# A change to a kernel

A Trainium2 kernel in Tile for eight cores. Each change is traced through the code before it is run; then its result is given, and at the end why.

## The inputs

From the reference program:

~~~python
kernel_name = 'mk_adj_resnorm_d2_adj_128_1c81bb'
~~~

The reference program's inputs, by name, type and shape, before any split over the cores:

~~~text
x: bfloat16 [2708, 128]
adj: bfloat16 [2708, 2708]
L0_gnn_msg_w: bfloat16 [128, 256]
L0_gnn_msg_b: bfloat16 [128]
L0_gnn_upd_w: bfloat16 [128, 256]
L0_gnn_upd_b: bfloat16 [128]
L0_gnn_ln_w: bfloat16 [128]
L0_gnn_ln_b: bfloat16 [128]
L1_gnn_Wq: bfloat16 [128, 128]
L1_gnn_bq: bfloat16 [128]
L1_gnn_Wk: bfloat16 [128, 128]
L1_gnn_bk: bfloat16 [128]
L1_gnn_Wv: bfloat16 [128, 128]
L1_gnn_bv: bfloat16 [128]
L1_gnn_Ws: bfloat16 [128, 128]
L1_gnn_bs: bfloat16 [128]
L1_gnn_Wb: bfloat16 [384, 1]
~~~

## The kernel

This version passes the check below. Parts that the changes do not touch are left out, as marked.

~~~python
import contextlib
import numpy as np
import ml_dtypes
import concourse.bass as bass
import concourse.tile as tile
from concourse import mybir
BF = mybir.dt.bfloat16
F32 = mybir.dt.float32
U16 = mybir.dt.uint16
I16 = mybir.dt.int16
I32 = mybir.dt.int32
U8 = mybir.dt.uint8
A = mybir.AluOpType
AX = mybir.AxisListType
ACT = mybir.ActivationFunctionType
N = 2708
D = 128
NC = 8
R = 339
P = 113
T = 3
LAST = N - R
DUP = 7 * R - LAST
COLS = NC * R
SEG = 170
NSEG = 16
K = 24
NE = 8
E = NE * 128
ECAP = 1020
LMAX = 60.0
H, C = 4, 32
def input_shard_spec():
    return {}
def kernel(tc, ins, outs):
    nc = tc.nc
# ... lines 37 to 68 left out
    with contextlib.ExitStack() as es:
        cpool = es.enter_context(tc.sbuf_pool(name="cpool", bufs=1))
# ... lines 71 to 74 left out
        def small():
            return ps_s.tile([128, 512], F32, name="ps_small")
        def big():
            return ps_b.tile([128, 512], F32, name="ps_big")
        def acc():
            return ps_a.tile([128, 512], F32, name="ps_acc")
        keyb = [cpool.tile([128, N], F32, name=f"key{t}") for t in range(2)]
        key = [keyb[t % 2][0:P] for t in range(T)]
        wide = cpool.tile([128, N], F32, name="wide")
        iotae = cpool.tile([P, E], I16, name="iotae")
        pexp = cpool.tile([128, 1], F32, name="pexp")
        CH = [(0, 4 * SEG), (4 * SEG, 8 * SEG), (8 * SEG, N)]
        def key_cols(t, c0, c1):
            lo = key[t][:].bitcast(U16).rearrange("p (c two) -> p c two", two=2)[:, :, 0]
            nc.gpsimd.iota(lo[:, c0:c1], pattern=[[1, c1 - c0]], base=c0 + (DUP if c0 >= 7 * R else 0), channel_multiplier=0)
        for c0, c1 in ((0, 4 * SEG), (4 * SEG, 8 * SEG), (8 * SEG, 7 * R), (7 * R, N)):
            key_cols(0, c0, c1)
# ... lines 92 to 95 left out
        adjb = [cpool.tile([128, N], BF, name=f"adj{t}") for t in range(T)]
        adjt = [a[0:P] for a in adjb]
        cbf = cpool.tile([128, cw], BF, name="cbf")
        xall = cpool.tile([P, NC, T, D], BF, name="xall")
        xo = cpool.tile([P, T, D], BF, name="xo")
        own = cpool.tile([P, T], F32, name="own")
        wmu = cpool.tile([128, 2, 256], BF, name="wmu")
        eidx = cpool.tile([128, NE], F32, name="eidx")
        w1 = cpool.tile([128, 5, 128], BF, name="w1")
        brow = cpool.tile([128, 7, 128], BF, name="brow")
        nc.vector.memset(brow[:], 0.0)
        bcol = cpool.tile([128, 3], BF, name="bcol")
        bc = cpool.tile([P, 5, 128], BF, name="bc")
# ... lines 109 to 141 left out
        def at(when, fn, *args):
            steps.append((when, len(steps), fn, args))
        def emit():
            for _, _, fn, args in sorted(steps, key=lambda e: e[:2]):
                fn(*args)
            steps.clear()
        V, S, G, PE = nc.vector, nc.scalar, nc.gpsimd, nc.tensor
        def lnorm_stats(src, name):
            st = wk.tile([P, nc.vector.BN_STATS_DIM], F32, name=name + "_st")
            mv = wk.tile([P, nc.vector.BN_AGGR_DIM], F32, name=name + "_mv")
            rs = wk.tile([P, 1], F32, name=name + "_rs")
            nc.vector.bn_stats(out=st[:], in_=src)
            nc.vector.bn_aggr(out=mv[:], in_=st[:])
            nc.gpsimd.tensor_scalar(out=rs[:], in0=mv[:, 1:2], scalar1=1e-5, scalar2=None, op0=A.add)
            nc.gpsimd.tensor_tensor(out=rs[:], in0=rs[:], in1=pexp[0:P], op=A.pow)
            return mv, rs
        fj = cpool.tile([P, N], BF, name="fj")
        cneg = cpool.tile([128, 2], F32, name="cneg")
        nc.vector.memset(cneg[:, 1:2], -LMAX)
        x1T = cpool.tile([128, T, 128], BF, name="x1T")
        nc.vector.memset(x1T[:, :, P:128], 0.0)
        lflag = cpool.tile([H, 1], BF, name="lflag")
        M = [cpool.tile([P, E], BF, name=f"M{t}") for t in range(T)]
        MT = [cpool.tile([128, NE, P], BF, name=f"MT{t}") for t in range(T)]
        MTa = [cpool.tile([128, NE, P], BF, name=f"MTa{t}") for t in range(T)]
        idxl = [cpool.tile([128, NE * 8], U16, name=f"idxl{t}") for t in range(T)]
        aii = [cpool.tile([P, 1], F32, name=f"aii{t}") for t in range(T)]
        dia = [cpool.tile([P, P], BF, name=f"dia{t}") for t in range(T)]
        W = 3 * K + 3
        tab = [cpool.tile([P, W], BF, name=f"tab{t}") for t in range(T)]
        rid = cpool.tile([P, 1], F32, name="rid")
# ... lines 173 to 175 left out
        cand = [cpool.tile([P, NSEG * 8], F32, name=f"cand{t}") for t in range(T)]
        deg = cpool.tile([P, T], F32, name="deg")
        ncap = cpool.tile([P, T], F32, name="ncap")
        sel = [cpool.tile([128, NE, 3], BF, name=f"sel{t}") for t in range(T)]
        selb = [cpool.tile([128, NE, W], BF, name=f"selb{t}") for t in range(T)]
        top = [cpool.tile([P, K], F32, name=f"top{t}") for t in range(T)]
        def halves(a, ty):
            return a[:].bitcast(ty).rearrange("p (k two) -> p k two", two=2)
        def key_copy(t, c0, c1, eng=S):
            (S.copy if eng is S else eng.tensor_copy)(out=halves(key[t], BF)[:, c0:c1, 1], in_=adjt[t][:, c0:c1])
        def seg_max(t, s):
            V.max(out=cand[t][:, 8 * s:8 * s + 8], in_=key[t][:, s * SEG:min(N, (s + 1) * SEG)])
        cnd = [cpool.tile([P, NSEG * 8], F32, name=f"cnd{t}") for t in range(T)]
        off = [cpool.tile([P, 2], F32, name=f"off{t}") for t in range(T)]
        dist = [cpool.tile([P, E], BF, name=f"dist{t}") for t in range(2)]
        po_t, kb_t, ohk_t, prod_t, rhs_t, pi_t, pq_t = {}, {}, {}, {}, {}, {}, {}
        def edge_chain(t, w):
            val = halves(top[t], BF)[:, :, 1]
            def c_cnd():
                V.scalar_tensor_tensor(out=cnd[t][:], in0=halves(cand[t], U16)[:, :, 0], scalar=own[:, t:t + 1], in1=cand[t][:], op0=A.not_equal, op1=A.mult)
            def c_max(k):
                V.max(out=top[t][:, 8 * k:8 * k + 8], in_=cnd[t][:])
            def c_rep(k):
                V.match_replace(out=cnd[t][:], in_to_replace=top[t][:, 8 * k:8 * k + 8], in_values=cnd[t][:], imm_value=0.0)
            def c_deg():
                vj = wk.tile([P, K], F32, name="vj")
                V.tensor_scalar(out=vj[:], in0=val, scalar1=0.0, scalar2=0.0, op0=A.is_gt, op1=A.add, accum_out=deg[:, t:t + 1])
            def c_degb():
                degb = po_t[t, 0] = wk.tile([P, 1], BF, name="degb")
                V.tensor_copy(out=degb[:], in_=deg[:, t:t + 1])
            def c_pre():
                degb = po_t[t, 0]
                po = po_t[t] = small()
                PE.matmul(po[0:P, 1:2], lhsT=cv["nsum"][0:P, 0:P], rhs=degb[:], start=True, stop=True)
                PE.matmul(po[0:P, 0:1], lhsT=cv["tri"][0:P, 0:P], rhs=degb[:], start=True, stop=True)
            def c_tab():
                b8 = top[t][:].bitcast(U8).rearrange("p (k four) -> p four k", four=4)
                G.tensor_copy(out=tab[t][:, 0:2 * K].rearrange("p (b k) -> p b k", b=2), in_=b8[:, 0:2, :])
                G.tensor_copy(out=tab[t][:, 2 * K:3 * K], in_=val)
            def c_off():
                V.tensor_copy(out=off[t][:], in_=po_t[t][0:P, 0:2])
            def c_off16():
                off16 = wk.tile([P, 1], U16, name="off16")
                V.tensor_copy(out=off16[:], in_=off[t][:, 0:1])
                V.tensor_copy(out=tab[t][:, 3 * K:3 * K + 2], in_=off16[:].bitcast(U8))
            def c_dist(h):
                S.activation(out=dist[t % 2][:, h * 512:(h + 1) * 512], in_=iotae[:, h * 512:(h + 1) * 512], func=ACT.Abs, bias=off[t][:, 1:2])
            def c_m(h):
                V.tensor_scalar(out=M[t][:, h * 512:(h + 1) * 512], in0=dist[t % 2][:, h * 512:(h + 1) * 512], scalar1=deg[:, t:t + 1], scalar2=None, op0=A.is_lt)
            def c_sel(h):
                pq = big()
                for i in range(4):
                    j = 4 * h + i
                    PE.matmul(pq[:, i * W:(i + 1) * W], lhsT=M[t][:, j * 128:(j + 1) * 128], rhs=tab[t][:], start=True, stop=True)
                S.copy(out=selb[t][:, 4 * h:4 * h + 4].rearrange("p a b -> p (a b)"), in_=pq[:, 0:4 * W])
            def c_kk():
                kk = kb_t[t, 0] = wk.tile([128, NE], F32, name="kk")
                V.scalar_tensor_tensor(out=kk[:], in0=selb[t][:, :, 3 * K + 1], scalar=-256.0, in1=eidx[:], op0=A.mult, op1=A.add)
            def c_kb():
                kb = kb_t[t] = wk.tile([128, NE], BF, name="kb")
                V.tensor_tensor(out=kb[:], in0=kb_t[t, 0][:], in1=selb[t][:, :, 3 * K], op=A.subtract)
            def c_ohk():
                ohk = ohk_t[t] = wk.tile([128, NE, K], BF, name="ohk")
                V.tensor_tensor(out=ohk[:], in0=cv["iotak"].unsqueeze(1).to_broadcast([128, NE, K]),
                                in1=kb_t[t][:].unsqueeze(2).to_broadcast([128, NE, K]), op=A.is_equal)
            def c_prod(b0, b1):
                if b0 == 0:
                    prod_t[t] = wk.tile([128, NE, 3, K], BF, name="prod")
                V.tensor_tensor(out=prod_t[t][:, :, b0:b1], in0=selb[t][:, :, b0 * K:b1 * K].rearrange("p i (b k) -> p i b k", b=b1 - b0),
                                in1=ohk_t[t][:].unsqueeze(2).to_broadcast([128, NE, b1 - b0, K]), op=A.mult)
            def c_sum(b0, b1):
                with nc.allow_low_precision("one nonzero term a sum"):
                    V.tensor_reduce(out=sel[t][:, :, b0:b1], in_=prod_t[t][:, :, b0:b1], axis=AX.X, op=A.add)
            def c_rhs():
                rhs2 = rhs_t[t] = wk.tile([128, 2, NE, 8], BF, name="rhs2")
                V.tensor_tensor(out=rhs2[:], in0=sel[t][:, :, 0:2].rearrange("p i b -> p b i").unsqueeze(3).to_broadcast([128, 2, NE, 8]),
                                in1=cv["maskg2"].rearrange("p (b g) -> p b g", b=2).unsqueeze(2).to_broadcast([128, 2, NE, 8]), op=A.mult)
            def c_idx():
                pi = small()
                for b in range(2):
                    PE.matmul(pi[:, 0:NE * 8], lhsT=cv["r16"], rhs=rhs_t[t][:, b].rearrange("p a b -> p (a b)"), start=(b == 0), stop=(b == 1))
                V.tensor_copy(out=idxl[t][:], in_=pi[:, 0:NE * 8])
# ... lines 258 to 282 left out
            at(w[2] + (2.4, 2.35, 2.4)[t], c_idx)
            at(w[2] + 2.7, lambda: G.indirect_copy(G0[t][:, 0:ECAP], dT[:], idxl[t][:], True))
        def mt_build(t, h):
            pt = big()[:].bitcast(BF)
            for i in range(4):
                PE.transpose(pt[:, i * 114:i * 114 + P], M[t][:, (4 * h + i) * 128:(4 * h + i + 1) * 128], ident[0:P, 0:P])
            S.copy(out=MT[t][:, 4 * h:4 * h + 4], in_=pt[:, 0:4 * 114].rearrange("k (s p) -> k s p", s=4)[:, :, 0:P])
        def mta_build(t, eng, h0, h1):
            eng.tensor_tensor(out=MTa[t][:, h0:h1], in0=MT[t][:, h0:h1], in1=sel[t][:, h0:h1, 2].unsqueeze(2).to_broadcast([128, h1 - h0, P]), op=A.mult)
        def diagonal(t):
            cdj = wk.tile([P, NSEG * 8], F32, name="cdj")
            V.scalar_tensor_tensor(out=cdj[:], in0=halves(cand[t], U16)[:, :, 0], scalar=own[:, t:t + 1], in1=halves(cand[t], BF)[:, :, 1],
                                   op0=A.is_equal, op1=A.mult, accum_out=aii[t][:])
            S.mul(out=dia[t][:], in_=ident[0:P, 0:P], mul=aii[t][:])
        NG = 4 * T
        NF = NG + 3 * T
        fl = cpool.tile([P, NF + 2 * T], F32, name="fl")
        flb = cpool.tile([P, NF + 2 * T], BF, name="flb")
        fs = cpool.tile([1, 2], F32, name="fs")
        def negatives(t, i):
            n = N // 4
            V.tensor_scalar(out=fj[:, i * n:(i + 1) * n], in0=adjt[t][:, i * n:(i + 1) * n], scalar1=0.0, scalar2=0.0, op0=A.min, op1=A.add,
                            accum_out=fl[:, 4 * t + i:4 * t + i + 1])
        def row_flags(t):
            cval = halves(cand[t], BF)[:, :, 1]
            o = NG + 3 * t
            S.activation(out=fj[:, 0:NSEG], in_=cval[:, 7::8], func=ACT.Sign, accum_out=fl[:, o:o + 1])
            S.activation(out=fj[:, 0:NSEG * 8], in_=cval, func=ACT.Sign, accum_out=fl[:, o + 1:o + 2])
            S.activation(out=fl[:, o + 2:o + 3], in_=off[t][:, 1:2], func=ACT.Relu, scale=-1.0, bias=ncap[:, t:t + 1])
            S.activation(out=fl[:, NF + t:NF + t + 1], in_=aii[t][:], func=ACT.Sign)
        def edge_caps():
            G.tensor_scalar(out=ncap[:], in0=deg[:], scalar1=-2.0 * ECAP, scalar2=None, op0=A.add)
        def core_flag():
            S.copy(out=fl[:, NF + T:NF + 2 * T], in_=deg[:])
            S.activation(out=flb[:, 0:NG], in_=fl[:, 0:NG], func=ACT.Sign, scale=-1.0)
            S.copy(out=flb[:, NG:NF + 2 * T], in_=fl[:, NG:NF + 2 * T])
            pf = small()
            PE.matmul(pf[0:1, 0:NF + 2 * T], lhsT=trii1[0:P], rhs=flb[:], start=True, stop=True)
            S.activation(out=fj[0:1, 0:2 * T], in_=pf[0:1, NF:NF + 2 * T], func=ACT.Copy, scale=-1.0, accum_out=fs[:, 0:1])
            S.activation(out=fj[0:1, 0:NF], in_=pf[0:1, 0:NF], func=ACT.Copy, accum_out=fs[:, 1:2])
            S.activation(out=yo[0:1, T * D:T * D + 1], in_=fs[:, 1:2], func=ACT.Sign, bias=fs[:, 0:1])
        G0 = [cpool.tile([128, E], BF, name=f"G0_{t}") for t in range(T)]
        for t in range(T):
            nc.vector.memset(G0[t][:, ECAP:E], 0.0)
        aggT = cpool.tile([128, T, 128], BF, name="aggT")
        nc.vector.memset(aggT[:, :, P:128], 0.0)
        x1 = cpool.tile([P, T, D], BF, name="x1")
        xb = cpool.tile([P, T, D], F32, name="xb")
        dT = cpool.tile([128, COLS], BF, name="dT")
        wT = cpool.tile([128, 4, 128], BF, name="wT")
        xoT = cpool.tile([128, T, 128], BF, name="xoT")
        nc.vector.memset(xoT[:, :, P:128], 0.0)
        s_sb = cpool.tile([P, T, D], BF, name="s_sb")
        gd = cpool.tile([P, T, D], BF, name="gd")
        def weights(w):
            pw = small()[:].bitcast(BF)
            for i in range(2):
                PE.transpose(pw[:, i * 128:(i + 1) * 128], wmu[:, w, i * 128:(i + 1) * 128], ident)
            S.copy(out=wT[:, 2 * w:2 * w + 2].rearrange("p a b -> p (a b)"), in_=pw[:, 0:256])
        def own_xT():
            px = small()[:].bitcast(BF)
            for t in range(T):
                PE.transpose(px[:, t * 114:t * 114 + P], xo[:, t, :], ident[0:P, 0:P])
            S.copy(out=xoT[:, :, 0:P], in_=px[:, 0:342].rearrange("k (t p) -> k t p", t=T)[:, :, 0:P])
        def own_s():
            psx = small()
            for t in range(T):
                o = psx[:, t * D:(t + 1) * D]
                PE.matmul(o, lhsT=xoT[:, t], rhs=wT[:, 0], start=True, stop=False)
                PE.matmul(o, lhsT=cv["row0"], rhs=brow[:, 0], start=False, stop=True)
            S.copy(out=s_sb[:].rearrange("p t d -> p (t d)"), in_=psx[0:P, 0:T * D])
        def own_d_msg():
            psd = small()
            for t in range(T):
                o = psd[:, t * D:(t + 1) * D]
                PE.matmul(o, lhsT=ident[0:P, :], rhs=s_sb[:, t], start=True, stop=False)
                PE.matmul(o, lhsT=xoT[:, t], rhs=wT[:, 1], start=False, stop=True)
            S.activation(out=gd[:].rearrange("p t d -> p (t d)"), in_=psd[0:P, 0:T * D], func=ACT.Gelu)
        xt_t = {}
        def d_xT(s):
            pt = big()[:].bitcast(BF)
            xt = xt_t[s] = wk.tile([128, 2 * T, P], BF, name="xt")
            for i in range(2 * T):
                PE.transpose(pt[:, i * 114:i * 114 + P], xall[:, s + i // T, i % T, :], ident[0:P, 0:P])
            S.copy(out=xt[:], in_=pt[:, 0:6 * 114].rearrange("k (s p) -> k s p", s=2 * T)[:, :, 0:P])
        def d_rows(s, h):
            pd = big()
            PE.matmul(pd[:, 0:R], lhsT=wT[:, 1], rhs=xt_t[s][:, h * T:(h + 1) * T], start=True, stop=True)
            S.copy(out=dT[:, (s + h) * R:(s + h + 1) * R].rearrange("k (p t) -> k t p", t=T),
                   in_=pd[:, 0:R].rearrange("k (t p) -> k t p", t=T))
        def w_prep():
            G.tensor_copy(out=w1[:, 2].rearrange("k (c h) -> k c h", h=H), in_=w1[:, 4].rearrange("k (h c) -> k c h", h=H))
            G.tensor_copy(out=brow[0:1, 4].rearrange("k (c h) -> k c h", h=H), in_=brow[0:1, 6].rearrange("k (h c) -> k c h", h=H))
        def x_bias():
            for t in range(T):
                G.tensor_tensor(out=xb[:, t], in0=xo[:, t], in1=bc[:, 1], op=A.add)
        pa_t, pm_t = {}, {}
        pp_t = {}
        def l0_pre(t, h):
            pm = pp_t[t, h] = acc() if (t, h) == (T - 1, 0) else big()
            for i in range(4):
                j = 4 * h + i
                PE.matmul(pm[:, i * D:(i + 1) * D], lhsT=M[t][:, j * 128:(j + 1) * 128], rhs=s_sb[:, t], start=(i == 0), stop=False)
        def l0_msg(t, h):
            msg = pm_t[t, h] = wk.tile([128, 4, D], BF, name=f"msg{h}")
            if (t, h) not in pp_t:
                l0_pre(t, h)
            pm = pp_t[t, h]
            for i in range(4):
                j = 4 * h + i
                PE.matmul(pm[:, i * D:(i + 1) * D], lhsT=G0[t][:, j * 128:(j + 1) * 128], rhs=ident, start=False, stop=(i == 3))
            S.activation(out=msg[:].rearrange("p a b -> p (a b)"), in_=pm[:], func=ACT.Gelu)
        def l0_agg(t, h):
            if h == 0:
                pa_t[t] = acc()
            for i in range(4):
                PE.matmul(pa_t[t][:, 0:P], lhsT=pm_t[t, h][:, i], rhs=MTa[t][:, 4 * h + i], start=(h == 0 and i == 0), stop=False)
            if h == 1:
                PE.matmul(pa_t[t][:, 0:P], lhsT=gd[:, t], rhs=dia[t][:], start=False, stop=True)
                S.copy(out=aggT[:, t, 0:P], in_=pa_t[t][:, 0:P])
        h_t = [cpool.tile([P, D], F32, name=f"h{t}") for t in range(T)]
        st_t = {}
        def u_gelu(t):
            pu = small()
            o = pu[:, 0:D]
            PE.matmul(o, lhsT=xoT[:, t], rhs=wT[:, 2], start=True, stop=False)
            PE.matmul(o, lhsT=cv["row0"], rhs=brow[:, 1], start=False, stop=False)
            PE.matmul(o, lhsT=aggT[:, t], rhs=wT[:, 3], start=False, stop=True)
            S.activation(out=h_t[t][:], in_=pu[0:P, 0:D], func=ACT.Gelu)
        def u_add(t):
            V.tensor_tensor(out=h_t[t][:], in0=h_t[t][:], in1=xo[:, t], op=A.add)
        def u_stats(t, n):
            st = st_t[t, n] = wk.tile([P, V.BN_STATS_DIM], F32, name=f"st{n}")
            V.bn_stats(out=st[:], in_=h_t[t][:])
        def u_aggr(t, n):
            mv = st_t[t, n, "mv"] = wk.tile([P, V.BN_AGGR_DIM], F32, name=f"mv{n}")
            V.bn_aggr(out=mv[:], in_=st_t[t, n][:])
        def u_rstd(t, n):
            rs = st_t[t, n, "rs"] = wk.tile([P, 1], F32, name=f"rs{n}")
            (V if t == T - 1 else G).tensor_scalar(out=rs[:], in0=st_t[t, n, "mv"][:, 1:2], scalar1=1e-5, scalar2=None, op0=A.add)
            G.tensor_tensor(out=rs[:], in0=rs[:], in1=pexp[0:P], op=A.pow)
        def u_ln1a(t):
            V.scalar_tensor_tensor(out=h_t[t][:], in0=h_t[t][:], scalar=st_t[t, 0, "mv"][:, 0:1], in1=bc[:, 0], op0=A.subtract, op1=A.mult)
        def u_ln1b(t):
            V.scalar_tensor_tensor(out=h_t[t][:], in0=h_t[t][:], scalar=st_t[t, 0, "rs"][:], in1=xb[:, t], op0=A.mult, op1=A.add)
        def u_ln2(t):
            V.tensor_scalar(out=x1[:, t], in0=h_t[t][:], scalar1=st_t[t, 1, "mv"][:, 0:1], scalar2=st_t[t, 1, "rs"][:], op0=A.subtract, op1=A.mult)
        def u_out(t):
            pt = small()[:].bitcast(BF)
            PE.transpose(pt[:, 0:P], x1[:, t], ident[0:P, 0:P])
            V.tensor_copy(out=x1T[:, t, 0:P], in_=pt[:, 0:P])
        def layer0(t, m0, m1, a0, a1, g, u, r1, r2):
            at(m0, l0_msg, t, 0)
            at(m1, l0_msg, t, 1)
            at(a0, l0_agg, t, 0)
            at(a1, l0_agg, t, 1)
            at(g, u_gelu, t)
            if u is None:
                at(r1, u_rstd, t, 0)
                at(r2, u_rstd, t, 1)
                return
            for when, fn_, a in ((u, u_add, ()), (u + .3, u_stats, (0,)), (u + .65, u_aggr, (0,)), (r1, u_rstd, (0,)), (u + .75, u_ln1a, ()),
                                 (r1 + .8, u_ln1b, ()), (r1 + 1.2, u_stats, (1,)), (r1 + 1.5, u_aggr, (1,)), (r2, u_rstd, (1,)), (r2 + .8, u_ln2, ()), (r2 + 1.2, u_out, ())):
                at(when, fn_, t, *a)
        xg = cpool.tile([128, T, NC, P], BF, name="xg")
        q = cpool.tile([P, T, D], BF, name="q")
        kvo = cpool.tile([P, T, 2 * D], BF, name="kvo")
        lii = cpool.tile([P, T, H], F32, name="lii")
        pvd = cpool.tile([P, T, D + H], BF, name="pvd")
        zb = cpool.tile([P, T], F32, name="zb")
        xrh = cpool.tile([P, T, D], F32, name="xrh")
        xs = cpool.tile([P, T, D], F32, name="xs")
        wa = cpool.tile([P, D], F32, name="wa")
        wb = cpool.tile([P, D], F32, name="wb")
        bcf = cpool.tile([128, 2], F32, name="bcf")
        kv = cpool.tile([128, COLS], F32, name="kv")
        kvb = kv[:].bitcast(BF).rearrange("k (s p t two) -> k s p t two", s=NC, t=T, two=2)
        yo = cpool.tile([P, T * D + 1], BF, name="yo")
        V.memset(yo[:, T * D:T * D + 1], 0.0)
        G1 = [cpool.tile([128, E], F32, name=f"G1_{t}") for t in range(T)]
        for t in range(T):
            nc.vector.memset(G1[t][:, ECAP:E], 0.0)
        nb = cpool.tile([128, 4], BF, name="nb")
        nn = cpool.tile([H, 4], F32, name="nn")
        ex = cpool.tile([H, 4], F32, name="ex")
        V.memset(ex[:, 0:2], 0.125)
        V.memset(ex[:, 2:4], 0.5)
        lab = [cpool.tile([128, D], F32, name=f"lab{i}") for i in range(2)]
        labb = [cpool.tile([128, D], BF, name=f"labb{i}") for i in range(2)]
        lna = cpool.tile([128, 2], F32, name="lna")
        def lb_gram():
            pw = small()
            for i in range(2):
                PE.matmul(pw[:, i * D:(i + 1) * D], lhsT=w1[:, i], rhs=w1[:, i], start=True, stop=True)
            for i in range(2):
                S.copy(out=lab[i][:], in_=pw[:, i * D:(i + 1) * D])
        def lb_mask():
            blk = headsel.unsqueeze(2).to_broadcast([128, H, C])
            for i in range(2):
                G.tensor_tensor(out=labb[i][:].rearrange("p (h c) -> p h c", h=H), in0=lab[i][:].rearrange("p (h c) -> p h c", h=H), in1=blk, op=A.mult)
                b = bcol[:, 2 - 2 * i:3 - 2 * i]
                G.tensor_tensor(out=nb[:, 2 + i:3 + i], in0=b, in1=b, op=A.mult)
        def lb_square():
            pw = small()
            for i in range(2):
                PE.matmul(pw[:, i * D:(i + 1) * D], lhsT=labb[i][:], rhs=labb[i][:], start=True, stop=True)
            for i in range(2):
                S.activation(out=lab[i][:], in_=pw[:, i * D:(i + 1) * D], func=ACT.Square, accum_out=lna[:, i:i + 1])
            S.copy(out=nb[:, 0:2], in_=lna[:])
        def lb_norm():
            pw = small()
            PE.matmul(pw[0:H, 0:4], lhsT=headsel, rhs=nb[:], start=True, stop=True)
            S.copy(out=nn[:], in_=pw[0:H, 0:4])
        def lb_bound():
            G.tensor_tensor(out=nn[:], in0=nn[:], in1=ex[:], op=A.pow)
            G.tensor_scalar(out=nn[:, 0:2], in0=nn[:, 0:2], scalar1=float(np.sqrt(D)), scalar2=None, op0=A.mult)
            G.tensor_tensor(out=nn[:, 0:2], in0=nn[:, 0:2], in1=nn[:, 2:4], op=A.add)
            G.tensor_tensor(out=nn[:, 0:1], in0=nn[:, 0:1], in1=nn[:, 1:2], op=A.mult)
        def lb_flag():
            S.activation(out=nn[:, 1:2], in_=nn[:, 0:1], func=ACT.Relu, bias=cneg[0:H, 1:2], scale=float(1.1 / np.sqrt(C)))
            S.activation(out=lflag[:], in_=nn[:, 1:2], func=ACT.Sign)
        ff = cpool.tile([1, 2], F32, name="ff")
        fi = cpool.tile([1, 1], I32, name="fi")
        def flag_count():
            pf = small()
            PE.matmul(pf[0:1, 0:NC], lhsT=trii1[0:P], rhs=yg12[:, :, 2 * D], start=True, stop=True)
            PE.matmul(pf[0:1, NC:NC + 1], lhsT=trii1[0:H], rhs=lflag[:], start=True, stop=True)
            S.activation(out=fj[0:1, 0:NC + 1], in_=pf[0:1, 0:NC + 1], func=ACT.Copy, accum_out=ff[:, 0:1])
            G.tensor_copy(out=fi[:], in_=ff[:, 0:1])
        def dense_path():
            sp = cpool
            blk = sp.tile([128, C, H], F32, name="sl_blk")
            nc.vector.tensor_copy(out=blk[:], in_=headsel.unsqueeze(1).to_broadcast([128, C, H]))
            mean = sp.tile([128, 128], F32, name="sl_mean")
            nc.vector.memset(mean[:], 1.0 / D)
            cols = sp.tile([128, 8], BF, name="sl_cols")
            for i, n in enumerate(["L0_gnn_msg_b", "L0_gnn_upd_b", "L0_gnn_ln_w", "L0_gnn_ln_b", "L1_gnn_bq", "L1_gnn_bk", "L1_gnn_bv", "L1_gnn_bs"]):
                nc.sync.dma_start(out=cols[:, i:i + 1], in_=ins[n][:].unsqueeze(1))
            wbc = sp.tile([128, 3], BF, name="sl_wbc")
            nc.sync.dma_start(out=wbc[:], in_=ins["L1_gnn_Wb"][:, :].rearrange("(a k) o -> k (a o)", a=3))
            cf = sp.tile([128, 8], F32, name="sl_cf")
            nc.vector.tensor_copy(out=cf[:], in_=cols[:])
            gw = sp.tile([128, 2], F32, name="sl_gw")
            nc.vector.tensor_tensor(out=gw[:, 0:1], in0=wbc[:, 0:1], in1=wbc[:, 2:3], op=A.add)
            nc.vector.tensor_tensor(out=gw[:, 1:2], in0=wbc[:, 1:2], in1=wbc[:, 2:3], op=A.subtract)
            x1t, ab, dn = adjb
            kT, vT = keyb[0][:].bitcast(BF)[:, 0:N], keyb[0][:].bitcast(BF)[:, N:2 * N]
            big_a, big_b = keyb[1], wide
            xc = sp.tile([128, 1], BF, name="sl_xc")
            cs = sp.tile([128, 16], F32, name="sl_cs")
            cb = sp.tile([128, 2], BF, name="sl_cb")
            qb = sp.tile([128, 128], BF, name="sl_qb")
            V = nc.vector
            nc.vector.tensor_copy(out=dn[:, 0:7 * R], in_=dT[:, 0:7 * R])
            nc.vector.tensor_copy(out=dn[:, 7 * R:N], in_=dT[:, 7 * R + DUP:COLS])
            def col_norm(dst, src, tmp):
                pn = small()
                nc.tensor.matmul(pn[:, 0:1], lhsT=mean[:], rhs=src, start=True, stop=True)
                V.tensor_tensor(out=tmp[:, 0:1], in0=src, in1=pn[:, 0:1], op=A.subtract)
                V.tensor_tensor(out=tmp[:, 1:2], in0=tmp[:, 0:1], in1=tmp[:, 0:1], op=A.mult)
                nc.tensor.matmul(pn[:, 1:2], lhsT=mean[:], rhs=tmp[:, 1:2], start=True, stop=True)
                V.tensor_scalar(out=tmp[:, 1:2], in0=pn[:, 1:2], scalar1=1e-5, scalar2=None, op0=A.add)
                nc.gpsimd.tensor_tensor(out=tmp[:, 1:2], in0=tmp[:, 1:2], in1=pexp[:], op=A.pow)
                V.tensor_tensor(out=dst, in0=tmp[:, 0:1], in1=tmp[:, 1:2], op=A.mult)
            with tc.For_i(0, N, 1) as i:
# ... lines 548 to 551 left out
                V.tensor_tensor(out=cs[:, 0:1], in0=pu[:, 0:1], in1=cf[:, 0:1], op=A.add)
                nc.scalar.activation(out=big_a[:], in_=dn[:], func=ACT.Gelu, bias=cs[:, 0:1])
                V.scalar_tensor_tensor(out=big_b[:], in0=big_a[:], scalar=1.0, in1=ab[:], op0=A.mult, op1=A.mult, accum_out=cs[:, 1:2])
                V.tensor_copy(out=cb[:, 0:1], in_=cs[:, 1:2])
                nc.tensor.matmul(pu[:, 1:2], lhsT=wT[:, 2], rhs=xc[:], start=True, stop=False)
                nc.tensor.matmul(pu[:, 1:2], lhsT=wT[:, 3], rhs=cb[:, 0:1], start=False, stop=True)
                nc.scalar.activation(out=cs[:, 2:3], in_=pu[:, 1:2], func=ACT.Gelu, bias=cf[:, 1:2])
                V.tensor_tensor(out=cs[:, 2:3], in0=cs[:, 2:3], in1=xc[:], op=A.add)
                col_norm(cs[:, 3:4], cs[:, 2:3], cs[:, 4:6])
# ... lines 561 to 563 left out
            for c0 in range(0, N, 512):
                c1 = min(N, c0 + 512)
                for j, (dst, w) in enumerate(((kT, w1[:, 1]), (vT, w1[:, 2]))):
                    pk = big()
                    nc.tensor.matmul(pk[:, 0:c1 - c0], lhsT=w, rhs=x1t[:, c0:c1], start=True, stop=True)
                    V.tensor_scalar(out=dst[:, c0:c1], in0=pk[:, 0:c1 - c0], scalar1=bcf[:, j:j + 1], scalar2=None, op0=A.add)
            with tc.For_i(0, N, 1) as i:
# ... lines 571 to 581 left out
                    pk = big()
                    nc.tensor.matmul(pk[:, 0:c1 - c0], lhsT=qb[:], rhs=kT[:, c0:c1], start=True, stop=True)
                    V.tensor_tensor(out=big_a[:, c0:c1], in0=pk[:, 0:c1 - c0], in1=big_b[:, c0:c1], op=A.add)
                V.tensor_reduce(out=cs[:, 2:3], in_=big_a[:], axis=AX.X, op=A.max)
                V.tensor_scalar(out=big_a[:], in0=big_a[:], scalar1=cs[:, 2:3], scalar2=None, op0=A.subtract)
                nc.scalar.activation(out=big_a[:], in_=big_a[:], func=ACT.Exp)
                V.scalar_tensor_tensor(out=big_b[:], in0=ab[:], scalar=0.0, in1=big_a[:], op0=A.not_equal, op1=A.mult, accum_out=cs[:, 3:4])
                V.scalar_tensor_tensor(out=big_a[:], in0=big_b[:], scalar=1.0, in1=vT[:], op0=A.mult, op1=A.mult, accum_out=cs[:, 4:5])
                V.tensor_scalar(out=cs[:, 3:4], in0=cs[:, 3:4], scalar1=1e-30, scalar2=None, op0=A.max)
                V.reciprocal(out=cs[:, 3:4], in_=cs[:, 3:4])
                V.tensor_tensor(out=cs[:, 4:5], in0=cs[:, 4:5], in1=cs[:, 3:4], op=A.mult)
                V.tensor_tensor(out=cs[:, 5:6], in0=cs[:, 4:5], in1=gw[:, 0:1], op=A.mult)
                V.scalar_tensor_tensor(out=cs[:, 5:6], in0=cs[:, 1:2], scalar=gw[:, 1:2], in1=cs[:, 5:6], op0=A.mult, op1=A.add)
                nc.tensor.matmul(pu[:, 2:3], lhsT=mean[:], rhs=cs[:, 5:6], start=True, stop=True)
                nc.scalar.activation(out=cs[:, 7:8], in_=pu[:, 2:3], func=ACT.Tanh, scale=0.5 * D)
                V.tensor_scalar(out=cs[:, 7:8], in0=cs[:, 7:8], scalar1=0.5, scalar2=0.5, op0=A.mult, op1=A.add)
                V.tensor_tensor(out=cs[:, 8:9], in0=cs[:, 1:2], in1=cs[:, 4:5], op=A.subtract)
                V.tensor_scalar(out=cs[:, 8:9], in0=cs[:, 8:9], scalar1=cs[:, 7:8], scalar2=cs[:, 4:5], op0=A.mult, op1=A.add)
                V.tensor_tensor(out=cs[:, 8:9], in0=cs[:, 8:9], in1=xc[:], op=A.add)
                col_norm(cb[:, 1:2], cs[:, 8:9], cs[:, 9:11])
                nc.sync.dma_start(out=out[bass.ds(i, 1), :].rearrange("o c -> c o"), in_=cb[:, 1:2])
        def own_proj(t):
            pq = small()
            PE.matmul(pq[:], lhsT=cv["row0"], rhs=brow[:, 2:6], start=True, stop=False)
            PE.matmul(pq[:], lhsT=x1T[:, t], rhs=w1[:, 0:4], start=False, stop=True)
            S.mul(out=q[:, t], in_=pq[0:P, 0:D], mul=float(1.0 / np.sqrt(np.float32(C))))
            S.copy(out=kvo[:, t], in_=pq[0:P, D:3 * D])
            S.mul(out=xrh[:, t], in_=pq[0:P, 3 * D:4 * D], mul=0.5)
        def own_xs(t, eng):
            eng.tensor_tensor(out=xs[:, t], in0=xrh[:, t], in1=x1[:, t], op=A.add)
        pd_t = [cpool.tile([P, 1], F32, name=f"pd{t}") for t in range(T)]
        def own_mask(t):
            G.tensor_scalar(out=pd_t[t][:], in0=aii[t][:], scalar1=0.0, scalar2=-1e4, op0=A.is_equal, op1=A.mult)
        def own_logit(t):
            lj = wk.tile([P, D], F32, name="lj")
            V.tensor_tensor(out=lj[:], in0=q[:, t], in1=kvo[:, t, 0:D], op=A.mult)
            V.tensor_reduce(out=lii[:, t], in_=lj[:].rearrange("p (h c) -> p h c", h=H), axis=AX.X, op=A.add)
        def own_exp(t):
            S.activation(out=pvd[:, t, D:D + H], in_=lii[:, t], func=ACT.Exp, bias=pd_t[t][:])
        def own_pv(t):
            V.tensor_tensor(out=pvd[:, t, 0:D].rearrange("p (c h) -> p c h", h=H), in0=kvo[:, t, D:2 * D].rearrange("p (c h) -> p c h", h=H),
                            in1=pvd[:, t, D:D + H].unsqueeze(1).to_broadcast([P, C, H]), op=A.mult)
            zj = wk.tile([P, D], F32, name="zj")
            V.scalar_tensor_tensor(out=zj[:], in0=xrh[:, t], scalar=1.0, in1=wb[:], op0=A.mult, op1=A.mult, accum_out=zb[:, t:t + 1])
        def warm(n):
            pw = acc()
            for i in range(n):
                PE.matmul(pw[:], lhsT=ident, rhs=w1[:, 0:4], start=True, stop=True)
        def kv_table(t, h, split):
            s = slice(h * 4, (h + 1) * 4)
            for j, w in enumerate((w1[:, 1], w1[:, 2])):
                pk = acc() if t == T - 1 and h and j else big()
                if (0, 0) < (t, h) < (T - 1, 0):
                    warm(1)
                PE.matmul(pk[:, 0:452], lhsT=w, rhs=xg[:, t, s], start=True, stop=True)
                o, i = kvb[:, s, :, t, j], pk[:, 0:452].rearrange("k (s p) -> k s p", s=4)
                if split and j:
                    V.tensor_scalar(out=o, in0=i, scalar1=bcf[:, j:j + 1], scalar2=None, op0=A.add)
                else:
                    S.activation(out=o, in_=i, func=ACT.Identity, bias=bcf[:, j:j + 1])
        def layer1_gather(t):
            G.indirect_copy(G1[t][:, 0:ECAP], kv[:], idxl[t][:], True)
        qe = [cpool.tile([128, E], BF, name=f"qe{t}") for t in range(T)]
        pr_t = [cpool.tile([128, E], BF, name=f"pr{t}") for t in range(2)]
        pvp_t = [cpool.tile([128, NE, D + H], BF, name=f"pvp{t}") for t in range(2)]
        pv_t, pl_t, o_t = {}, {}, {}
        den_t = [cpool.tile([P, H], F32, name=f"den{t}") for t in range(T)]
        ot_t = [cpool.tile([P, D], F32, name=f"ot{t}") for t in range(T)]
        df_t = [cpool.tile([P, D], F32, name=f"df{t}") for t in range(T)]
        o2_t = [cpool.tile([P, D], F32, name=f"o2{t}") for t in range(T)]
        z_t = cpool.tile([P, T], F32, name="z_t")
        def a_q(t, h):
            pq = big()
            PE.matmul(pq[:], lhsT=q[:, t], rhs=M[t][:, h * 512:(h + 1) * 512], start=True, stop=True)
            S.copy(out=qe[t][:, h * 512:(h + 1) * 512], in_=pq[:])
        def gcol(t):
            return G1[t][:].bitcast(BF).rearrange("p (c two) -> p c two", two=2)
        def a_prod(t, h):
            r = slice(h * 512, (h + 1) * 512)
            V.tensor_tensor(out=pr_t[t % 2][:, r], in0=qe[t][:, r], in1=gcol(t)[:, r, 0], op=A.mult)
        def a_v(t, h):
            pv = pv_t[t, h] = big()[:].bitcast(BF)
            for i in range(4):
                PE.transpose(pv[:, i * D:(i + 1) * D], gcol(t)[:, (4 * h + i) * 128:(4 * h + i + 1) * 128, 1], ident)
        def a_logit(t, h):
            pl = small()
            for i in range(4):
                j = 4 * h + i
                PE.matmul(pl[:, i * H:(i + 1) * H], lhsT=pr_t[t % 2][:, j * 128:(j + 1) * 128], rhs=headsel, start=True, stop=True)
            S.activation(out=pvp_t[t % 2][:, 4 * h:4 * h + 4, D:D + H], in_=pl[:, 0:4 * H].rearrange("p (a b) -> p a b", b=H), func=ACT.Exp)
        def a_pv(t, h):
            g = slice(4 * h, 4 * h + 4)
            pvp = pvp_t[t % 2]
            V.tensor_tensor(out=pvp[:, g, 0:D].rearrange("p a (c h) -> p a c h", h=H), in0=pv_t[t, h][:, 0:4 * D].rearrange("p (a c h) -> p a c h", a=4, h=H),
                            in1=pvp[:, g, D:D + H].unsqueeze(2).to_broadcast([128, 4, C, H]), op=A.mult)
        def a_own(t):
            po = o_t[t] = acc()
            PE.matmul(po[0:P, 0:D + H], lhsT=ident[0:P, 0:P], rhs=pvd[:, t], start=True, stop=False)
        def a_out(t, h):
            for i in range(4):
                j = 4 * h + i
                PE.matmul(o_t[t][0:P, 0:D + H], lhsT=MT[t][:, j], rhs=pvp_t[t % 2][:, j], start=False, stop=(j == NE - 1))
        def a_den(t):
            V.tensor_scalar(out=den_t[t][:], in0=o_t[t][0:P, D:D + H], scalar1=1e-30, scalar2=2.0, op0=A.max, op1=A.mult)
        def a_rec(t):
            V.reciprocal(out=den_t[t][:], in_=den_t[t][:])
        def a_div(t):
            V.tensor_tensor(out=ot_t[t][:].rearrange("p (c h) -> p c h", h=H), in0=o_t[t][0:P, 0:D].rearrange("p (c h) -> p c h", h=H),
                            in1=den_t[t][:].unsqueeze(1).to_broadcast([P, C, H]), op=A.mult)
        def a_gate(t):
            zj = wk.tile([P, D], F32, name="zj")
            V.scalar_tensor_tensor(out=zj[:], in0=ot_t[t][:], scalar=1.0, in1=wa[:], op0=A.mult, op1=A.mult, accum_out=z_t[:, t:t + 1])
            S.activation(out=z_t[:, t:t + 1], in_=z_t[:, t:t + 1], func=ACT.Tanh, bias=zb[:, t:t + 1])
        def a_diff(t, eng):
            eng.tensor_tensor(out=df_t[t][:], in0=xrh[:, t], in1=ot_t[t][:], op=A.subtract)
        def a_sum(t, eng):
            eng.tensor_tensor(out=o2_t[t][:], in0=xs[:, t], in1=ot_t[t][:], op=A.add)
        def a_mix(t):
            V.scalar_tensor_tensor(out=df_t[t][:], in0=df_t[t][:], scalar=z_t[:, t:t + 1], in1=o2_t[t][:], op0=A.mult, op1=A.add)
        def a_stats(t):
            st = st_t[t, 2] = wk.tile([P, V.BN_STATS_DIM], F32, name="st2")
            V.bn_stats(out=st[:], in_=df_t[t][:])
        def a_ln(t):
            (V if t == T - 1 else G).tensor_scalar(out=yo[:, t * D:(t + 1) * D], in0=df_t[t][:], scalar1=st_t[t, 2, "mv"][:, 0:1], scalar2=st_t[t, 2, "rs"][:], op0=A.subtract, op1=A.mult)
        def gates():
            G.tensor_tensor(out=wa[:], in0=bc[:, 2], in1=bc[:, 4], op=A.add)
            G.tensor_tensor(out=wb[:], in0=bc[:, 3], in1=bc[:, 4], op=A.subtract)
            G.tensor_copy(out=bcf[:], in_=bcol[:, 0:2])
        z = 54.2
        e = z + 11.75
        dum = cpool.tile([1, 1], F32, name="dum")
        V.memset(dum[:], 0.0)
        at(11.0, lambda: S.activation(out=dum[:], in_=dum[:], func=ACT.Gelu))
        at(14.1, weights, 0)
        at(14.2, weights, 1)
        for i, w in enumerate((11.1, 11.2, 11.3)):
            at(w, key_copy, 0, *CH[i])
        at(13.9, key_copy, 1, 0, 8 * SEG, S)
        at(17.5, key_copy, 1, 8 * SEG, N, G)
        at(20.5, key_copy, 2, 0, 8 * SEG, G)
        at(22.1, key_copy, 2, 8 * SEG, N, G)
        for s in range(NSEG):
            at(12.5 + .25 * s, seg_max, 0, s)
            at(17.6 + .46 * s, seg_max, 1, s)
            at(25.8 + .35 * s, seg_max, 2, s)
        edge_chain(0, (17.5, 21.1, 23.8))
        edge_chain(1, (25.9, 29.4, 32.2))
        edge_chain(2, (32.0, 34.8, 37.2))
        for w, fn_, a in ((16.8, d_xT, (0,)), (17.4, d_xT, (2,)), (18.0, d_rows, (0, 0)), (18.3, d_rows, (0, 1)), (22.97, d_xT, (4,)),
                          (22.95, d_rows, (2, 0)), (22.96, d_rows, (2, 1)), (22.98, d_xT, (6,)), (23.0, d_rows, (4, 0)), (23.1, d_rows, (4, 1)),
                          (23.7, d_rows, (6, 0)), (24.0, d_rows, (6, 1)), (26.25, own_xT, ()), (26.9, own_s, ()), (28.0, own_d_msg, ()),
                          (23.7, w_prep, ()), (28.5, x_bias, ()), (28.6, gates, ()),
                          (32.5, lb_gram, ()), (33.8, lb_mask, ()), (42.0, lb_square, ()), (45.6, lb_norm, ()), (51.2, lb_bound, ()), (z + 9.5, lb_flag, ())):
            at(w, fn_, *a)
        at(32.0, diagonal, 0)
        at(30.3, mt_build, 0, 0)
        at(30.35, mt_build, 0, 1)
        at(31.6, mta_build, 0, G, 0, NE)
        layer0(0, 32.7, 33.6, 34.3, 35.1, 35.8, None, 39.0, 44.4)
        for w, fn_, a in ((36.3, u_add, (0,)), (36.4, u_stats, (0, 0)), (36.5, u_aggr, (0, 0)), (39.9, u_ln1a, (0,)),
                          (40.2, u_ln1b, (0,)), (40.4, u_stats, (0, 1)), (40.6, u_aggr, (0, 1)), (45.1, u_ln2, (0,)), (46.7, u_out, (0,))):
            at(w, fn_, *a)
        at(40.3, diagonal, 1)
        at(33.6, mt_build, 1, 0)
        at(33.7, mt_build, 1, 1)
        at(39.75, mta_build, 1, V, 0, 4)
        at(39.8, mta_build, 1, V, 4, NE)
        layer0(1, 39.8, 40.0, 41.0, 41.3, 41.8, None, 44.5, 46.15)
        for w, fn_, a in ((42.8, u_add, (1,)), (43.0, u_stats, (1, 0)), (43.2, u_aggr, (1, 0)), (43.3, u_ln1a, (1,)),
                          (45.6, u_ln1b, (1,)), (45.7, u_stats, (1, 1)), (46.1, u_aggr, (1, 1)), (47.55, u_ln2, (1,)), (47.6, u_out, (1,))):
            at(w, fn_, *a)
        at(40.7, diagonal, 2)
        at(38.9, l0_pre, 2, 0)
        at(38.95, l0_pre, 2, 1)
        at(38.5, mt_build, 2, 0)
        at(38.6, mt_build, 2, 1)
        at(40.9, mta_build, 2, V, 0, 4)
        at(41.0, mta_build, 2, V, 4, NE)
        layer0(2, 44.4, 44.8, 45.8, 46.5, 47.1, 47.2, 47.9, 49.45)
        for i, w in enumerate((41.1, 41.15, 41.2, z + 6.47, 48.4, 49.5, 50.9, 50.92, 50.94, 50.96, z + 1.45, z + 6.45)):
            at(w, negatives, i // 4, i % 4)
        yg0 = cpool.tile([P, NC, D], BF, name="yg0")
        yg12 = cpool.tile([P, NC, 2 * D + 1], BF, name="yg12")
        with tc.manual_schedule(), contextlib.ExitStack() as ces:
            cc = None
            def open_cc(*shared):
                nonlocal cc
                ces.close()
                cc = ces.enter_context(tc.collective(replica_groups=[list(range(NC))], shared_outs=list(shared), sems=T))
            def send(t):
                cc.remote_dma_broadcast_einops(xg[:, t], x1T[:, t, 0:P], remote_sem=cc.sems[t], repeat="R k p -> S k R p")
            def recv(t):
                cc.wait_inc(cc.sems[t], 16, acquire=[xg[:, t]])
            def dest(t):
                return yg12[:, :, (t - 1) * D:t * D + (t == T - 1)] if t else yg0[:]
            def send_out(t):
                cc.remote_dma_broadcast_einops(dest(t), yo[:, t * D:(t + 1) * D + (t == T - 1)], remote_sem=cc.sems[t], repeat="R p c -> S p R c")
            def store(*ts):
                for t in ts:
                    cc.wait_inc(cc.sems[t], 16, acquire=[dest(t)])
                y, t0, n = (yg12 if ts[0] else yg0), ts[0], len(ts)
                nc.sync.dma_start(out=out[0:7 * R, :].rearrange("(s p t) c -> p s t c", s=7, t=T)[:, :, t0:t0 + n], in_=y[:, 0:7, 0:n * D].rearrange("p s (t c) -> p s t c", c=D))
                last = out[LAST:N, :].rearrange("(p t) c -> p t c", t=T)
                p0 = [-(-(DUP - t) // T) for t in ts]
                for i, t in enumerate(ts):
                    if p0[i] < max(p0):
                        nc.sync.dma_start(out=last[p0[i]:max(p0), t], in_=y[p0[i]:max(p0), 7, i * D:(i + 1) * D])
                nc.sync.dma_start(out=last[max(p0):P, t0:t0 + n], in_=y[max(p0):P, 7, 0:n * D].rearrange("p (t c) -> p t c", c=D))
            at(45.6, open_cc, xg[:])
            at(46.8, send, 0)
            at(47.85, send, 1)
            at(51.1, send, 2)
            at(47.88, recv, 0)
            at(48.7, recv, 1)
            at(52.5, recv, 2)
            for h in range(2):
                at(47.9 + .1 * h, kv_table, 0, h, False)
                at((48.8, 50.7)[h], kv_table, 1, h, False)
                at(52.6 + .1 * h, kv_table, 2, h, True)
            at(51.0, own_proj, 0)
            at(47.2, warm, 6)
            at(47.65, warm, 2)
            at(51.1, warm, 1)
            at(z + .02, own_proj, 1)
            at(z + .3, own_proj, 2)
            at(47.4, lambda: S.activation(out=dum[:], in_=dum[:], func=ACT.Exp))
            for t in range(T):
                at(46.3, own_mask, t)
                at(z + (.12, .4, 1.4)[t], own_xs, t, V)
                at((52.9, z + .15, z + 1.12)[t], own_logit, t)
                at(z + (.25, .8, 1.5)[t], own_exp, t)
                at(z + (.35, 1.1, 1.6)[t], own_pv, t)
                at(z + 3.9 * t - .2, layer1_gather, t)
                for h in range(2):
                    at(z + (.1, 1.2, 2.)[t] + .1 * h, a_q, t, h)
                at(z + (3.2, 5.6, 9.4)[t], row_flags, t)
            at(46.4, edge_caps)
            at(e + 1.9, core_flag)
            at(e - .1, lambda: open_cc(yg0[:], yg12[:]))
            for w, fn_, t, *a in (
                    (z + 4.1, a_prod, 0, 0), (z + 4.1, a_v, 0, 0), (z + 4.7, a_prod, 0, 1), (z + 4.7, a_logit, 0, 0), (z + 4.75, a_v, 0, 1), (z + 5.3, a_logit, 0, 1),
                    (z + 5.4, a_own, 0), (z + 6.0, a_pv, 0, 0), (z + 6.2, a_out, 0, 0), (z + 6.4, a_pv, 0, 1), (z + 6.6, a_out, 0, 1), (z + 7.6, a_den, 0), (z + 7.7, a_rec, 0),
                    (z + 7.75, a_div, 0), (z + 7.8, a_gate, 0),
                    (z + 7.9, a_v, 1, 0), (z + 7.95, a_prod, 1, 0), (z + 8.0, a_logit, 1, 0), (z + 8.05, a_v, 1, 1), (z + 8.5, a_prod, 1, 1), (z + 8.6, a_logit, 1, 1),
                    (z + 9.1, a_own, 1), (z + 9.1, a_pv, 1, 0), (z + 9.2, a_out, 1, 0), (z + 9.3, a_diff, 0, V), (z + 9.4, a_sum, 0, V),
                    (z + 9.5, a_pv, 1, 1), (z + 9.6, a_out, 1, 1), (z + 9.9, a_mix, 0), (z + 10.2, a_stats, 0), (z + 10.5, u_aggr, 0, 2), (z + 10.55, a_den, 1), (z + 10.7, a_rec, 1),
                    (z + 10.8, a_div, 1), (z + 11.0, a_gate, 1), (e + .15, a_diff, 1, G), (e + .2, a_sum, 1, G),
                    (e, a_v, 2, 0), (e, a_prod, 2, 0), (e + .1, u_rstd, 0, 2), (e + .4, a_logit, 2, 0), (e + .45, a_v, 2, 1), (e + 1.7, a_mix, 1), (e + .6, a_prod, 2, 1), (e + 1.1, a_logit, 2, 1),
                    (e + 2.0, a_stats, 1), (e + 1.25, a_own, 2), (e + 2.1, u_aggr, 1, 2), (e + 1.3, a_pv, 2, 0), (e + 1.4, a_out, 2, 0), (e + 2.15, u_rstd, 1, 2), (e + 1.45, a_ln, 0),
                    (e + 1.65, a_pv, 2, 1), (e + 1.7, a_out, 2, 1), (e + 1.9, send_out, 0), (e + 2.2, a_ln, 1), (e + 2.4, send_out, 1),
                    (e + 2.9, a_den, 2), (e + 3.0, a_rec, 2), (e + 3.1, a_div, 2), (e + 3.3, a_gate, 2),
                    (e + 3.5, a_diff, 2, V), (e + 3.7, a_sum, 2, V), (e + 4.1, a_mix, 2), (e + 4.5, a_stats, 2), (e + 4.8, u_aggr, 2, 2), (e + 5.0, u_rstd, 2, 2), (e + 5.8, a_ln, 2), (e + 6.0, send_out, 2)):
                at(w, fn_, t, *a)
            at(e + 4.5, store, 0)
            at(e + 7.5, store, 1, 2)
            at(e + 8., flag_count)
            emit()
        fv = nc.values_load(fi[0:1, 0:1], min_val=0, max_val=NC + H)
        with tc.If(fv > 0):
            dense_path()
~~~

## The check

Each version is built for the chip and then run in the instruction-level simulator with its race detector on. The run must end, and the outputs must be finite and agree with the reference within bounds. A version can fail by a data race, a semaphore race, a deadlock, NaN or inf, wrong values, a read of memory that it has not written, or a refusal by the build. The simulator fills memory that was never written with NaN and refuses most reads of bytes that still belong to an earlier tile. Tile gives a tile its slot at its first write; tiles of one tag take their slots in the order in which the code first writes them, while other ready work may be reordered; a deadlock over slots is found when the kernel is built.

## Change 1, to the kernel above

~~~diff
--- before.py
+++ after.py
@@ -701,8 +701,14 @@
         def a_stats(t):
             st = st_t[t, 2] = wk.tile([P, V.BN_STATS_DIM], F32, name="st2")
             V.bn_stats(out=st[:], in_=df_t[t][:])
+        nm_t = [cpool.tile([P, 1], F32, name=f"nm{t}") for t in range(T - 1)]
+        def a_nm(t):
+            G.tensor_scalar(out=nm_t[t][:], in0=st_t[t, 2, "mv"][:, 0:1], scalar1=st_t[t, 2, "rs"][:], scalar2=-1.0, op0=A.mult, op1=A.mult)
         def a_ln(t):
-            (V if t == T - 1 else G).tensor_scalar(out=yo[:, t * D:(t + 1) * D], in0=df_t[t][:], scalar1=st_t[t, 2, "mv"][:, 0:1], scalar2=st_t[t, 2, "rs"][:], op0=A.subtract, op1=A.mult)
+            if t < T - 1:
+                S.activation(out=yo[:, t * D:(t + 1) * D], in_=df_t[t][:], func=ACT.Identity, bias=nm_t[t][:], scale=st_t[t, 2, "rs"][:])
+                return
+            V.tensor_scalar(out=yo[:, t * D:(t + 1) * D], in0=df_t[t][:], scalar1=st_t[t, 2, "mv"][:, 0:1], scalar2=st_t[t, 2, "rs"][:], op0=A.subtract, op1=A.mult)
         def gates():
             G.tensor_tensor(out=wa[:], in0=bc[:, 2], in1=bc[:, 4], op=A.add)
             G.tensor_tensor(out=wb[:], in0=bc[:, 3], in1=bc[:, 4], op=A.subtract)
@@ -758,7 +764,7 @@
         at(40.9, mta_build, 2, V, 0, 4)
         at(41.0, mta_build, 2, V, 4, NE)
         layer0(2, 44.4, 44.8, 45.8, 46.5, 47.1, 47.2, 47.9, 49.45)
-        for i, w in enumerate((41.1, 41.15, 41.2, z + 6.47, 48.4, 49.5, 50.9, 50.92, 50.94, 50.96, z + 1.45, z + 6.45)):
+        for i, w in enumerate((41.1, 41.15, 41.2, 47.56, 48.4, 49.5, 50.9, 50.92, 50.94, 50.96, 50.97, z + 6.45)):
             at(w, negatives, i // 4, i % 4)
         yg0 = cpool.tile([P, NC, D], BF, name="yg0")
         yg12 = cpool.tile([P, NC, 2 * D + 1], BF, name="yg12")
@@ -776,9 +782,12 @@
                 return yg12[:, :, (t - 1) * D:t * D + (t == T - 1)] if t else yg0[:]
             def send_out(t):
                 cc.remote_dma_broadcast_einops(dest(t), yo[:, t * D:(t + 1) * D + (t == T - 1)], remote_sem=cc.sems[t], repeat="R p c -> S p R c")
-            def store(*ts):
-                for t in ts:
-                    cc.wait_inc(cc.sems[t], 16, acquire=[dest(t)])
+            waited = set()
+            def store(*ts, after=()):
+                for t in ts + after:
+                    if t not in waited:
+                        waited.add(t)
+                        cc.wait_inc(cc.sems[t], 16, acquire=[dest(t)])
                 y, t0, n = (yg12 if ts[0] else yg0), ts[0], len(ts)
                 nc.sync.dma_start(out=out[0:7 * R, :].rearrange("(s p t) c -> p s t c", s=7, t=T)[:, :, t0:t0 + n], in_=y[:, 0:7, 0:n * D].rearrange("p s (t c) -> p s t c", c=D))
                 last = out[LAST:N, :].rearrange("(p t) c -> p t c", t=T)
@@ -823,16 +832,16 @@
                     (z + 5.4, a_own, 0), (z + 6.0, a_pv, 0, 0), (z + 6.2, a_out, 0, 0), (z + 6.4, a_pv, 0, 1), (z + 6.6, a_out, 0, 1), (z + 7.6, a_den, 0), (z + 7.7, a_rec, 0),
                     (z + 7.75, a_div, 0), (z + 7.8, a_gate, 0),
                     (z + 7.9, a_v, 1, 0), (z + 7.95, a_prod, 1, 0), (z + 8.0, a_logit, 1, 0), (z + 8.05, a_v, 1, 1), (z + 8.5, a_prod, 1, 1), (z + 8.6, a_logit, 1, 1),
-                    (z + 9.1, a_own, 1), (z + 9.1, a_pv, 1, 0), (z + 9.2, a_out, 1, 0), (z + 9.3, a_diff, 0, V), (z + 9.4, a_sum, 0, V),
-                    (z + 9.5, a_pv, 1, 1), (z + 9.6, a_out, 1, 1), (z + 9.9, a_mix, 0), (z + 10.2, a_stats, 0), (z + 10.5, u_aggr, 0, 2), (z + 10.55, a_den, 1), (z + 10.7, a_rec, 1),
+                    (z + 9.1, a_own, 1), (z + 9.1, a_pv, 1, 0), (z + 9.2, a_out, 1, 0), (e + .01, a_diff, 0, G), (e + .02, a_sum, 0, G),
+                    (z + 9.5, a_pv, 1, 1), (z + 9.6, a_out, 1, 1), (e + 1.5, a_mix, 0), (e + 1.75, a_stats, 0), (e + 1.8, u_aggr, 0, 2), (z + 10.55, a_den, 1), (z + 10.7, a_rec, 1),
                     (z + 10.8, a_div, 1), (z + 11.0, a_gate, 1), (e + .15, a_diff, 1, G), (e + .2, a_sum, 1, G),
-                    (e, a_v, 2, 0), (e, a_prod, 2, 0), (e + .1, u_rstd, 0, 2), (e + .4, a_logit, 2, 0), (e + .45, a_v, 2, 1), (e + 1.7, a_mix, 1), (e + .6, a_prod, 2, 1), (e + 1.1, a_logit, 2, 1),
-                    (e + 2.0, a_stats, 1), (e + 1.25, a_own, 2), (e + 2.1, u_aggr, 1, 2), (e + 1.3, a_pv, 2, 0), (e + 1.4, a_out, 2, 0), (e + 2.15, u_rstd, 1, 2), (e + 1.45, a_ln, 0),
-                    (e + 1.65, a_pv, 2, 1), (e + 1.7, a_out, 2, 1), (e + 1.9, send_out, 0), (e + 2.2, a_ln, 1), (e + 2.4, send_out, 1),
+                    (e, a_v, 2, 0), (e, a_prod, 2, 0), (e + 2.1, u_rstd, 0, 2), (e + 2.12, a_nm, 0), (e + .4, a_logit, 2, 0), (e + .45, a_v, 2, 1), (e + 1.7, a_mix, 1), (e + .6, a_prod, 2, 1), (e + 1.1, a_logit, 2, 1),
+                    (e + 2.0, a_stats, 1), (e + 1.25, a_own, 2), (e + 2.1, u_aggr, 1, 2), (e + 1.3, a_pv, 2, 0), (e + 1.4, a_out, 2, 0), (e + 2.4, u_rstd, 1, 2), (e + 2.2, a_ln, 0),
+                    (e + 1.65, a_pv, 2, 1), (e + 1.7, a_out, 2, 1), (e + 2.3, send_out, 0), (e + 2.5, a_nm, 1), (e + 3.35, a_ln, 1), (e + 3.4, send_out, 1),
                     (e + 2.9, a_den, 2), (e + 3.0, a_rec, 2), (e + 3.1, a_div, 2), (e + 3.3, a_gate, 2),
                     (e + 3.5, a_diff, 2, V), (e + 3.7, a_sum, 2, V), (e + 4.1, a_mix, 2), (e + 4.5, a_stats, 2), (e + 4.8, u_aggr, 2, 2), (e + 5.0, u_rstd, 2, 2), (e + 5.8, a_ln, 2), (e + 6.0, send_out, 2)):
                 at(w, fn_, t, *a)
-            at(e + 4.5, store, 0)
+            at(e + 4.5, lambda: store(0, after=(1,)))
             at(e + 7.5, store, 1, 2)
             at(e + 8., flag_count)
             emit()
~~~

### Trace

1. The hunks, in the diff's order.
   - New cpool tiles `nm0`, `nm1` ([P,1] F32). New `a_nm` runs on Pool.
   - `a_ln` for t=0,1 moves from Pool to an ACT Identity with pointer scale and bias. t=2 stays on `V`.
   - `negatives` index 3 (t=0,i=3) goes from z+6.47 to 47.56; index 10 (t=2,i=2) goes from z+1.45 to 50.97. It touches `fj`, `fl`, `adjt`.
   - `store` gains `after` and a `waited` set over `cc.sems[t]`, `yg0`, `yg12`.
   - The step list moves t=0's diff, sum, mix, stats, aggr, rstd, ln and send, and t=1's rstd, ln and send, and adds `a_nm`. Wk tags involved are `st2`, `mv2`, `rs2`. `store` of 0 also waits for 1.

2. `nm_t` writers and readers. `range(T - 1)` makes indices 0 and 1. `a_nm` is called for 0 (e+2.12) and 1 (e+2.5); `a_ln` reads it at e+2.2 and e+3.35. `a_ln` with t=2 takes the `V` line and never indexes `nm_t[2]`. Each tile is written over all 113 rows before its read, and each has its own storage.

3. Operands of the new instructions. `G.tensor_scalar` reads `mv[:, 0:1]`, a pointer scalar `rs` and immediate -1.0, all in SBUF, so Pool's lack of a PSUM port is not touched. The ACT line reads `df_t[t]` F32 in SBUF and writes bf16 in SBUF. The Trainium skill's ScalarE page has ACTIVATE computing func(scale*in+bias), with scale and bias each allowed as a per-partition [128,1] pointer, so the form is legal. The value is rs*x + (mean*rs*-1), equal to (x-mean)*rs up to fp32 rounding before the bf16 store. Values hold.

4. Emit order for t=0. `emit` sorts by time, then by insertion.
   - `a_div` z+7.75, `a_gate` z+7.8, `a_diff` e+.01, `a_sum` e+.02, `a_mix` e+1.5, `a_stats` e+1.75, `u_aggr` e+1.8, `u_rstd` e+2.1, `a_nm` e+2.12, `a_ln` e+2.2, `send_out` e+2.3.
   - Since e = z+11.75, e+.01 lies after `a_gate`. Every producer precedes its consumer in trace order. `xs[:, 0]` was written at z+.12.
   - The Pool forms of diff and sum read `xrh`, `xs`, `ot_t`, all cpool tiles in SBUF.

5. Emit order for t=1. `a_mix` e+1.7, `a_stats` e+2.0, `u_aggr` e+2.1, `u_rstd` e+2.4, `a_nm` e+2.5, `a_ln` e+3.35, `send_out` e+3.4. The diff and sum stay at e+.15 and e+.2. No consumer comes first, and the dictionary keys `(1, 2, "mv")` and `(1, 2, "rs")` exist when `a_nm` runs.

6. Does a wk tag now hold two live tiles where one slot exists? `mv2` of t=0 is written at e+1.8 and last read by `a_nm` at e+2.12. `mv2` of t=1 is written by `u_aggr` at e+2.1, before that read. At the tie e+2.1, `u_rstd` of 0 stands earlier in the list than `u_aggr` of 1, so only `a_nm` overlaps. Formerly the last read was `a_ln` at e+1.45, so the overlap is new. With one slot, `u_aggr` of 1 would need a release that comes later in the emitted order, but on another engine: `V` would wait for Pool's `a_nm(0)`, which needs nothing from `V` after `u_aggr` of 0, so that is a wait and not a deadlock. The pool's `bufs` stands in lines left out.

7. Do printed lines bound that `bufs`? `wk.tile([128, 2 * T, P], BF, name="xt")` comes from the same pool with no own count. `d_xT(0)` writes at 16.8, `d_xT(2)` writes at 17.4, and `d_rows(0, 0)` and `d_rows(0, 1)` read the first `xt` at 18.0 and 18.3. All are emitted inside `tc.manual_schedule()` in that order, so two `xt` tiles can be live at once; but ACT writes them and PE reads them, and the region fixes the order only within each engine, so the order alone does not show two slots. The same occurs for s=4 and s=6 (22.97, 22.98, then the reads at 23.0 and 23.1). `mv2` does not need two slots either: with one, `V` waits at `u_aggr` of 1 for Pool's `a_nm(0)`; t=2's write at e+4.8 comes after both earlier tiles' last reads (e+2.12, e+2.5).

8. The other wk tags. `st2`: written e+1.75, read e+1.8; next written e+2.0, read e+2.1; then e+4.5. `rs2`: t=0 written e+2.1, last read by `a_ln` e+2.2; t=1 written e+2.4, last read e+3.35; t=2 written e+5.0. One slot suffices for either. No allocation of `small`, `big` or `acc` moved, so the PSUM slot sequence is as before.

9. Can the new ACT position close a loop between engines? ACT at e+2.2 waits for Pool at e+2.12, which waits for `V` at e+1.8, which waits for Pool at e+.02. Each edge points back in the order. ACT's work after it (`a_gate` of 2 at e+3.3) is only delayed; nothing that `a_ln` needs comes after it. No cycle forms.

10. The moved `negatives`. Index 3 writes `fj[:, 2031:2708]` and `fl[:, 3:4]`; index 10 writes `fj[:, 1354:2031]` and `fl[:, 10:11]`. `adjt[0]` and `adjt[2]` are inputs already read by `key_copy` by 22.1, with no printed rewrite before `dense_path`. `core_flag` reads `fl` at e+1.9, later than all twelve. `fj` is scratch; its overlapping ACT and DVE writes are ordered by Tile's WAW tracking.

11. `store` by hand. At e+4.5 `ts + after` is (0, 1): both are new, so sems[0] and sems[1] are each waited by 16, acquiring `yg0` and columns 0:128 of `yg12`. `ts` stays (0,), so `y` is `yg0` and n is 1. At e+7.5 `ts` is (1, 2): 1 is in `waited`, 2 is waited, and the DMA reads both halves of `yg12` after both acquires. Each semaphore is waited once, as before, so no second wait asks for another 16. `recv` does not use the set, so the first collective is not confused with this one.

12. Could the earlier wait on sems[1] hang? It needs every core's `send_out(1)`, emitted at e+3.4, before e+4.5. That send depends on nothing after the wait. `send_out(2)` at e+6.0 is not needed by it. A peer's later write of `yg12` columns 128:257 is disjoint from 0:128, and its reader waits on sems[2].

13. `yo` pieces. ACT writes columns 0:128 and 128:256, `V` writes 256:384, and `core_flag` writes column 384. Each send reads its own columns after their writer, and the ACT-to-DMA edge is a tracked read after write.

14. Weighing: the riskiest new access is `a_nm(0)` reading `mv2` after t=1's `mv2` is written. With one slot `V` would only wait for Pool's `a_nm(0)`, and with two both tiles are live, which closes it. Space growth is two [P,1] tiles. No fault is found, so a pass is forecast, with small residual doubt over the unprinted pool lines.

Verdict before the run: it passes the check (chance of passing: 88 in 100).

### Result

The version passed the check.

## Why change 1 passed

A near version deadlocked:

~~~text
concourse.bass_interp.DeadlockException: Deadlock detected!
 Core 5 deadlocked waiting for Sem105 (collective_4_88), sem=16 is_ge 32 in instruction I-2421
 Core 5 deadlocked waiting for Sem97 (barrier_Pool_Activation_PE_DVE_SP_release), sem=0 is_ge 1 in instruction I-2357
 Core 3 deadlocked wait
~~~

From that version to this one:

~~~diff
--- before.py
+++ after.py
@@ -783,7 +783,10 @@
             def send_out(t):
                 cc.remote_dma_broadcast_einops(dest(t), yo[:, t * D:(t + 1) * D + (t == T - 1)], remote_sem=cc.sems[t], repeat="R p c -> S p R c")
+            waited = set()
             def store(*ts, after=()):
                 for t in ts + after:
-                    cc.wait_inc(cc.sems[t], 16, acquire=[dest(t)])
+                    if t not in waited:
+                        waited.add(t)
+                        cc.wait_inc(cc.sems[t], 16, acquire=[dest(t)])
                 y, t0, n = (yg12 if ts[0] else yg0), ts[0], len(ts)
                 nc.sync.dma_start(out=out[0:7 * R, :].rearrange("(s p t) c -> p s t c", s=7, t=T)[:, :, t0:t0 + n], in_=y[:, 0:7, 0:n * D].rearrange("p s (t c) -> p s t c", c=D))
~~~

The change makes `store(0, after=(1,))` and later `store(1, 2)` both loop over t=1. `cc.wait_inc` announces a gain rather than executing a wait, so each call on `cc.sems[1]` adds 16 to the count that later accesses of `dest(1)` and the kernel's end expect. The pushes in `send_out` use `repeat=`, each sender adding 2, so the eight senders give 16 once for t=1. The lines `if t not in waited:` and `waited.add(t)` make the announcement once: t=0 and 1 at e+4.5, t=2 alone at e+7.5.

The near version lacks those lines and calls `cc.wait_inc(cc.sems[t], 16, acquire=[dest(t)])` twice for t=1. Its message, "sem=16 is_ge 32", is that second announcement: 16 arrived and 32 was demanded. The message names only `collective_4_88`; that it is `cc.sems[1]` is read from the sole differing lines, which drop only the second call for t=1. The release barrier over Pool, Activation, PE, DVE and SP, still at 0, is likely other engines held behind that wait.

The rule, that announced gains accumulate, comes from the settled fact about `wait_inc` and the message. What a chip does was not run.

The trace in hindsight. The forecast was right. Step 11 decided it: "no second wait asks for another 16" is the 32 that the near version met. Step 12 is false where it speaks of "the earlier wait on sems[1]" and a send that "depends on nothing after the wait": the call only announces a count and holds no engine; the later reads of `dest(1)`, the DMAs of `store(1, 2)` at e+7.5, wait. Its conclusion survives. For the same reason step 1's "`store` of 0 also waits for 1" and step 11's "are each waited by 16" are false: the DMAs of `store(0, after=(1,))` read only `yg0`, so they wait for the count on `cc.sems[0]` and not for that on `cc.sems[1]`. Step 10's remark on "overlapping ACT and DVE writes" of `fj` holds for the kernel but is not needed at these hunks: both moved calls are `V.tensor_scalar`, on columns 2031:2708 and 1354:2031, and the printed ACT writes of `fj` stay within columns 0:128. Steps 6 and 7 did not turn on the left-out pool line: with one slot `V` only waits for Pool's `a_nm(0)`, and with two both tiles are live; the pass settles the residual doubt for the build.

To carry over. When a change makes two calls announce the same collective semaphore through `cc.wait_inc`, add up the announced counts per semaphore and compare them with what the senders deliver, here 16 once.
